# A change to a kernel

A Trainium2 kernel in raw Bass. Each change is traced through the code before it is run; then its result is given, and at the end why.

## The kernel

This version passes the check below. Parts that the changes do not touch are left out, as marked.

~~~python
from contextlib import ExitStack
import numpy as np
import concourse.bass as bass
from concourse import mybir
F32 = mybir.dt.float32
F32R = mybir.dt.float32r
ALU = mybir.AluOpType
ACT = mybir.ActivationFunctionType
AX = mybir.AxisListType
B, C, HH, WW = 32, 64, 16, 16
N = HH * WW
P = 128
Q = B // 2
NT = Q * 2 * 2
# ... lines 15 to 18 left out
G = 4
# ... lines 20 to 36 left out
def stage_norm(nc, sem, A, K, Xc, xn, wqkv, brow, rows2, wproj, rowk, sely, epsv, T):
    with ExitStack() as st:
        def sb(name, shape, dt=F32):
            return st.enter_context(nc.sbuf_tensor(name, shape, dt))
# ... lines 41 to 226 left out
def stage_qkv(nc, sem, A, K, xn, wqkv, brow, rows2, rowk, sely, mask, bp, epsv, T, QKf, V, FM, S):
    with ExitStack() as st:
        def sb(name, shape, dt=F32):
            return st.enter_context(nc.sbuf_tensor(name, shape, dt))
# ... lines 231 to 394 left out
def stage_attend(nc, sem, A, K, Xc, QKf, V, FM, wproj, mask, bp, X, WR, XD, zeros, zeroed, weights_in):
    with ExitStack() as st:
        def sb(name, shape, dt=F32):
            return st.enter_context(nc.sbuf_tensor(name, shape, dt))
# ... lines 399 to 411 left out
        with nc.Block() as block:
            @block.sync
            def _(sp):
                load_weights(sp, A, "L2_ffn", WR, weights_in)
                sp.wait_ge(zeros_set, 1)
                for part in range(PARTS):
# ... lines 418 to 523 left out
class LayerNorm:
    def __init__(self, nc, sem, st, tag, X, out, done, room=None, sq=None):
        self.X, self.out, self.done = X, out, done
        self.xm = st.enter_context(nc.sbuf_tensor(tag + "xm", [P, Q, 2, 2 * C], F32))[:] if room is None else room
# ... lines 528 to 546 left out
    def center(self, dve, g):
        dve.wait_ge(self.mean_done, g + 1)
        dve.tensor_tensor(self.rows(self.xm, g), self.rows(self.X, g),
                          self.cols(self.mean, g).unsqueeze(2).to_broadcast([P, NT // G, C]),
                          ALU.add).then_inc(self.centered, 1)
# ... lines 552 to 565 left out
    def sum(self, dve, then, g):
        s = self.cols(self.mean, g)
        then(dve.tensor_reduce(s, self.rows(self.X, g), AX.X, ALU.add))
        dve.tensor_scalar(s, s, -1.0 / C, None, ALU.mult).then_inc(self.mean_done, 1)
    def variance(self, dve, then, g):
        s = self.cols(self.var, g)
        dve.wait_ge(self.squared, g + 1)
        then(dve.tensor_reduce(s, self.sq[:, g % 2].rearrange("p (r c) -> p r c", c=C), AX.X, ALU.add))
        dve.tensor_scalar(s, s, 1.0 / C, 1e-5, ALU.mult, ALU.add).then_inc(self.var_done, 1)
    def normalize(self, dve, then, g):
        dve.wait_ge(self.sd_done, g + 1)
        then(dve.reciprocal(self.cols(self.r, g), self.cols(self.var, g)))
        for o, i, r in self.out(g):
            ins = dve.tensor_tensor(o, i, r, ALU.mult)
        ins.then_inc(self.done, 1)
    def part_scalar_by_group(self, act, part):
        for g in (2 * part, 2 * part + 1):
            self.square(act, g)
            self.root(act, g)
    def part_vector_by_group(self, dve, then, part, rows):
        a, b = 2 * part, 2 * part + 1
        self.sum(dve, then, a)
        self.center(dve, a)
        rows()
        self.variance(dve, then, a)
        self.normalize(dve, then, a)
        self.sum(dve, then, b)
        self.center(dve, b)
        self.variance(dve, then, b)
        self.normalize(dve, then, b)
    def part_scalar(self, act, part):
        for g in (2 * part, 2 * part + 1):
            self.square(act, g)
        for g in (2 * part, 2 * part + 1):
            self.root(act, g)
    def part_vector(self, dve, then, part, more=lambda g: None):
        groups = (2 * part, 2 * part + 1)
        for step in (self.sum, lambda dve, then, g: self.center(dve, g), self.variance, self.normalize):
            for g in groups:
                step(dve, then, g)
        for g in groups:
            more(g)
    def vector(self, dve, then):
        for g in range(G + 3):
            if g < G:
                self.sum(dve, then, g)
            if 0 <= g - 2 < G:
                self.variance(dve, then, g - 2)
            if 0 <= g - 3 < G:
                self.normalize(dve, then, g - 3)
# ... lines 616 to 621 left out
def plain_norm_out(ln_of, xn):
    def out(g):
        ln, k = ln_of(), NT // G
        return [(ln.rows(ln.xm if xn is None else xn, g), ln.rows(ln.xm, g), ln.r[:, g * k:(g + 1) * k].unsqueeze(2).to_broadcast([P, k, C]))]
    return out
def stage_pool(nc, sem, A, K, X, LW):
    with ExitStack() as st:
        def sb(name, shape, dt=F32):
            return st.enter_context(nc.sbuf_tensor(name, shape, dt))
        ps = st.enter_context(nc.psum_tensor("p_ps", [P, 8, BANK], F32))
        H = sb("p_h", [P, Q, 2, 2 * C])
# ... lines 633 to 652 left out
        ln = LayerNorm(nc, sem, st, "p_", X, plain_norm_out(lambda: ln, H), normed)
        def by_batch(t, par):
            return t[:, :, par, :].rearrange("p q (b c) -> p c q b", b=2)
        with nc.Block() as block:
# ... lines 657 to 676 left out
            def _(pool):
                pool.memset(sw[:], 0.0).then_inc(zeroed, 1)
                pool.memset(wbd[:], 0.0).then_inc(zeroed, 1)
                ln.pool(pool)
# ... lines 681 to 707 left out
            def _(act):
                ln.scalar(act)
# ... lines 710 to 723 left out
            def _(dve):
                then = counter(dve, own_v)
                ln.vector(dve, then)
# ... lines 727 to 742 left out
                for par in range(2):
                    ins = dve.tensor_tensor_scan(s[:, par, 1:B + 1], ex[:, par, 0], ex[:, par, 1], 0.0,
                                                 ALU.mult, ALU.add)
                then(ins)
                then(dve.reciprocal(rs[:], s[:, :, 1:B + 1]))
                dve.tensor_tensor(co[:, :, 1, :], ex[:, :, 1, :], rs[:], ALU.mult)
                then(dve.tensor_tensor(co[:, :, 0, :], ex[:, :, 0, :], rs[:], ALU.mult))
                dve.tensor_tensor(co[:, :, 0, :], co[:, :, 0, :], s[:, :, 0:B], ALU.mult).then_inc(a_ready, 1)
                weigh(dve, 0)
                dve.wait_ge(weighed[0], 1)
                for par in range(2):
                    dve.wait_ge(spread, par + 1)
                    dve.wait_ge(weighed[par], 1)
                    dve.tensor_tensor_scan(BH[:, par], AE[:, par], BH[:, par], 0.0, ALU.mult, ALU.add
                                           ).then_inc(scanned, 1)
                add(dve, 1)
BS = 256
PARTS = 2
TH = NT // PARTS
UNIT = 2
SB = 4
BSB = BS // SB
NU = -(-(2 * TH * P // BS + E - 1) // UNIT)
NBLK = NU * UNIT
WC = 2 * HID + C
I32 = mybir.dt.int32
class Mixture:
    def __init__(self, nc, sem, kept, A, K, X, L, WR, XD, YD, GY):
        def sb(name, shape, dt=F32):
            return kept.enter_context(nc.sbuf_tensor(L + name, shape, dt))
        self.nc, self.A, self.K, self.X, self.L, self.WR, self.XD, self.YD = nc, A, K, X, L, WR, XD, YD
        self.mx = sb("mx", [P, PARTS, 6, TH])
        self.slot = sb("slot", [P, PARTS, 2, TH], I32)
# ... lines 776 to 781 stand in the diff
        self.g_loaded, self.normed = sems("gl", "nm")
        self.tr_mm, self.tr_ev, self.lg_mm, self.lg_out, self.exp_in, self.exp_out = sems("tm", "te", "lm", "lv", "xi", "xo")
        self.counted, self.ranked, self.owned, self.slotted = sems("cn", "rk", "ow", "sl")
        self.scattered = sems(*(f"sc{h}" for h in range(PARTS)))
        self.gathered = sems(*(f"ga{j}" for j in range(PARTS * 4)))
        self.ln = LayerNorm(nc, sem, kept, L, X, plain_norm_out(lambda: self.ln, None), self.normed, room=0, sq=0)
    def tiles_room(self, st, tag, parts):
        self.ln.xm = st.enter_context(self.nc.sbuf_tensor(self.L + tag + "xm", [P, len(parts) * Q // PARTS, 2, 2 * C], F32))[:]
        for part in parts:
            tiles = self.ln.xm.rearrange("p q a (b c) -> p (q a b) c", b=2)
            self.XN[part] = tiles[:, part % len(parts) * TH:(part % len(parts) + 1) * TH]
    def routing_room(self, st, tag, ps, sq=None, **lent):
        def sb(name, shape, dt=F32):
            if name in lent:
                return lent[name]
            return st.enter_context(self.nc.sbuf_tensor(self.L + tag + name, shape, dt))
        self.ps = ps
        self.ln.sq = sb("sq", [P, 2, QG * 4 * C])[:] if sq is None else sq
        self.XT = sb("xt", [P, 4, 4 * P])
        self.lg, self.key, self.one1 = sb("lg", [P, TH, E]), sb("key", [P, TH, E]), sb("one1", [P, TH, E])
        self.tot, self.cum, self.off = sb("tot", [P, E, TH], F32R), sb("cum", [P, E, TH]), sb("off", [P, E, TH])
        self.nbk = sb("nbk", [P, E, TH * P // BS])
        self.blk = sb("blk", [P, 4, E])
        self.own = sb("own", [P, NBLK, E])
        self.ownf = sb("ownf", [P, NBLK])
        self.slotf = sb("slotf", [P, TH])
    def blocks_room(self, st, sem):
        def sb(name, shape, dt=F32):
            return st.enter_context(self.nc.sbuf_tensor(self.L + name, shape, dt))
        def sems(*names):
            return [sem(self.L + n) for n in names]
        self.xb = sb("xb", [P, 4, SB * C])
        self.xc = sb("xc", [P, 2, 2, P])
# ... lines 815 to 828 left out
    def sync(self, sp):
        def load(n):
            part = n // NU
            if n % NU == 0:
                sp.wait_ge(self.scattered[part], 16 * 2 * TH)
            if n >= 4:
                sp.wait_ge(self.turned, n - 3)
            rows = self.XD[part].rearrange("(n p s) c -> n p (s c)", p=P, s=SB)
            sp.dma_start(self.xb[:, n % 4], rows[n % NU]).then_inc(self.x_in[n % 4], 16)
        def store(n):
            sp.wait_ge(self.y_out, n + 1)
            rows = self.YD[n // NU].rearrange("(n b p s h) c -> n s p b (h c)", b=UNIT, p=BSB, s=2, h=2)
            for s in range(2):
                sp.dma_start(rows[n % NU, s], self.yb[s * BSB:(s + 1) * BSB, n % 4].rearrange("p (b x) -> p b x", b=UNIT)
                             ).then_inc(self.stored[n % 4], 16)
        for part in range(PARTS):
            for n in range(NU + 4):
                if n < NU:
                    load(part * NU + n)
                if n >= 4:
                    store(part * NU + n - 4)
        for j in range(4):
            sp.wait_ge(self.stored[j], 32 * ((PARTS * NU + 3 - j) // 4))
    def scatter(self, pool, part):
        for k in range(2):
            pool.wait_ge(self.slotted, 2 * part + k + 1)
            for t in range(TH):
                pool.indirect_dma_start(self.XD[part], bass.IndirectOffsetOnAxis(self.slot[:, part, k, t:t + 1], 0),
                                        self.XN[part][:, t], None
                                        ).then_inc(self.scattered[part], 16)
    def gather(self, pool, part):
        if part < PARTS - 1:
            for j in range(4):
                pool.wait_ge(self.stored[j], 32 * (((part + 1) * NU + 3 - j) // 4))
        for t in range(TH):
            for k in range(2):
# ... lines 865 to 870 stand in the diff
            pe.wait_ge(self.normed, k // 2 + 1)
            if k >= 2:
                pe.wait_ge(self.tr_ev, k - 1)
            for u in range(4):
                i = 8 * (k % 4) + 2 * u
                ins = pe.transpose(ps[:, k % 2, u * P:(u + 1) * P],
                                   self.XN[part][:, i:i + 2].rearrange("p t c -> p (t c)"), K["ident"][:])
            ins.then_inc(self.tr_mm, 1)
        pe.wait_ge(self.g_loaded, 48)
        if part:
            pe.wait_ge(self.lg_out, part)
        for i in range(TH):
            pe.wait_ge(self.tr_ev, 4 * part + i // 8 + 1)
            half = slice(i % 2 * C, (i % 2 + 1) * C)
            ins = pe.matmul(ps[:, 2 + i % 2, i // 2 * E:(i // 2 + 1) * E],
                            self.XT[half, i // 8, i // 2 % 4 * P:(i // 2 % 4 + 1) * P], self.gw[half], start=True, stop=True)
        ins.then_inc(self.lg_mm, 1)
        between()
        pe.wait_ge(self.counted, part + 1)
        m = self.tot[:].rearrange("p e t -> p (e t)")
        pe.matmul(ps[:, 6, :], K["upper"][:], m, start=True, stop=True)
        pe.matmul(ps[:, 7, :], K["ones"][:], m, start=True, stop=True).then_inc(self.ranked, 1)
        pe.wait_ge(self.slotted, 2 * part + 2)
    def experts(self, eng, engine, n, b0, b1):
        if n % NU == 0:
            eng.wait_ge(self.owned, n // NU + 1)
        owners = self.owner[0:1, n // NU, n % NU * UNIT + b0:n % NU * UNIT + b1]
        _, found = self.nc.values_load_multi_w_load_instructions(owners, engines=[engine], min_val=0, max_val=E - 1)
        return found
    def stage(self, eng, engine, copy, n, b0, b1, done):
        found = self.experts(eng, engine, n, b0, b1)
        if n >= 3:
            eng.wait_ge(self.up, n - 2)
# ... lines 904 to 906 left out
    def tensor(self, pe):
# ... lines 908 to 916 left out
            pe.wait_ge(self.xc_out, n + 1)
            pe.wait_ge(self.w_act, n + 1)
            pe.wait_ge(self.w_dve, n + 1)
            if n >= 2:
                pe.wait_ge(self.prod, n - 1)
            for b in range(UNIT):
                for w in range(2):
                    for half in range(2):
                        rows = slice(half * C, (half + 1) * C)
                        ins = pe.matmul(ps[:, 2 + n % 2 * 2 + half, w * BS + b * P:w * BS + (b + 1) * P],
                                        self.wr[rows, n % 3, b, w * HID:(w + 1) * HID],
                                        self.xc[rows, n % 2, :, b * BSB:(b + 1) * BSB], start=True, stop=True)
            ins.then_inc(self.up, 1)
        def down(n, found):
            if n >= 2:
                pe.wait_ge(self.y_out, n - 1)
            pe.wait_ge(self.prod, n + 1)
            for b in range(UNIT):
                for half in range(2):
                    c0 = (2 * b + half) * C
                    ins = pe.matmul(ps[:, 6 + n % 2, c0:c0 + C], self.hid[:, n % 2, b, half],
                                    self.WR[:, bass.ds(found[b], 1), 2 * HID:WC], start=True, stop=True)
            ins.then_inc(self.down, 1)
        found = {}
        for part in range(PARTS):
            first, last = part * NU, (part + 1) * NU
            for n in range(first - 2, last):
                if n + 2 < last:
                    found[n + 2] = self.experts(pe, mybir.EngineType.PE, n + 2, 0, UNIT)
                    turn(n + 2)
                if first <= n + 1 < last:
                    up(n + 1)
                if n >= first:
# ... lines 950 to 956 stand in the diff
                act.wait_ge(self.lg_mm, part)
            act.copy(self.XT[:, k % 4], ps[:, k % 2, :]).then_inc(self.tr_ev, 1)
        between()
        act.wait_ge(self.exp_in, part + 1)
        act.activation(self.mx[:, part, 3], self.mx[:, part, 2], ACT.Exp).then_inc(self.exp_out, 1)
    def scalar(self, act):
        ps = self.ps
        def tokens(n):
            act.wait_ge(self.turned, n + 1)
            if n >= 2:
                act.wait_ge(self.up, n - 1)
            act.copy(self.xc[:, n % 2].rearrange("p s n -> p (s n)"), ps[:, n % 2, 0:2 * P]).then_inc(self.xc_out, 1)
        def silu(n):
            act.wait_ge(self.up, n + 1)
            if n >= 2:
                act.wait_ge(self.prod, n - 1)
            bank = 2 + n % 2 * 2
            act.activation(self.gate[:, n % 2], ps[:, bank:bank + 2, 0:BS], ACT.Silu).then_inc(self.silu, 1)
        for part in range(PARTS):
            first, last = part * NU, (part + 1) * NU
            for n in range(first - 2, last):
                if n + 2 < last:
                    tokens(n + 2)
                    self.stage(act, mybir.EngineType.Activation, act.copy, n + 2, 0, UNIT // 2, self.w_act)
                if first <= n + 1 < last:
                    silu(n + 1)
    def route_vector(self, dve, then, part, between=lambda: None):
        nc, ln, ps, K, mx = self.nc, self.ln, self.ps, self.K, self.mx
        full = [P, TH, E]
        lg, key, one1, blk = self.lg, self.key, self.one1, self.blk
# ... lines 987 to 993 stand in the diff
            return m[:, k].unsqueeze(2).to_broadcast(full)
        if part == 0:
            dve.wait_ge(self.g_loaded, 48)
        dve.wait_ge(self.lg_mm, part + 1)
        both = ps[:, 2:4, 0:TH // 2 * E].rearrange("p a (t e) -> p t a e", e=E)
        dve.tensor_tensor(lg[:].rearrange("p (t a) e -> p t a e", a=2), both,
                          self.gb[:].unsqueeze(1).unsqueeze(1).to_broadcast([P, TH // 2, 2, E]), ALU.add).then_inc(self.lg_out, 1)
        dve.wait_ge(self.lg_out, part + 1)
        for k, one in ((0, one1), (1, key)):
            then(dve.tensor_reduce(m[:, k], lg[:], AX.X, ALU.max))
            then(dve.tensor_tensor(key[:], lg[:], wide(k), ALU.is_equal))
            then(dve.scalar_tensor_tensor(out=key[:], in0=key[:], scalar=-64.0, in1=iota,
                                          op0=ALU.mult, op1=ALU.add))
            then(dve.tensor_reduce(m[:, 5], key[:], AX.X, ALU.min))
            if k == 1:
                dve.tensor_tensor(m[:, 2], m[:, 1], m[:, 0], ALU.subtract).then_inc(self.exp_in, 1)
            then(dve.tensor_tensor(one[:], key[:], wide(5), ALU.is_equal))
            if k == 0:
                then(dve.scalar_tensor_tensor(out=lg[:], in0=one1[:], scalar=-BIG, in1=lg[:],
                                              op0=ALU.mult, op1=ALU.add))
        dve.tensor_tensor(by_tile(self.tot[:]), one1[:], key[:], ALU.add).then_inc(self.counted, 1)
        dve.wait_ge(self.exp_out, part + 1)
        then(dve.tensor_scalar(m[:, 4], m[:, 3], 1.0, None, ALU.add))
        then(dve.reciprocal(m[:, 4], m[:, 4]))
        then(dve.tensor_tensor(m[:, 5], m[:, 3], m[:, 4], ALU.mult))
        dve.wait_ge(self.ranked, part + 1)
        flat = "p e t -> p (e t)"
        then(dve.tensor_tensor_scan(self.cum[:].rearrange(flat), K["reset"][:], ps[:, 7, :], 0.0,
                                    ALU.mult, ALU.add))
        n_e = self.cum[:, :, TH - 1:TH]
        nb = self.nbk.shape[2]
        then(dve.tensor_tensor(self.nbk[:], n_e.to_broadcast([P, E, nb]),
                               K["fill"][:, 0:nb].unsqueeze(1).to_broadcast([P, E, nb]), ALU.is_gt))
# ... lines 1027 to 1044 left out
    def vector(self, dve, then):
# ... lines 1046 to 1053 left out
                              ps[:, bank:bank + 2, BS:2 * BS].rearrange(parts, c=P), ALU.mult).then_inc(self.prod, 1)
        def result(n):
            dve.wait_ge(self.down, n + 1)
            if n >= 4:
                dve.wait_ge(self.stored[n % 4], 32 * (n // 4))
            dve.tensor_copy(self.yb[:, n % 4], ps[:, 6 + n % 2, 0:SB * C]).then_inc(self.y_out, 1)
        def weights(n):
            self.stage(dve, mybir.EngineType.DVE, dve.tensor_copy, n, UNIT // 2, UNIT, self.w_dve)
        for part in range(PARTS):
            first, last = part * NU, (part + 1) * NU
            for n in range(first, first + 2):
                weights(n)
            product(first)
            for n in range(first, last):
                if n + 2 < last:
                    weights(n + 2)
                if n + 1 < last:
                    product(n + 1)
                result(n)
    def combine(self, dve, then, part):
        for j in range(4):
            self.combine_quarter(dve, then, part, j)
    def combine_quarter(self, dve, then, part, j):
        TQ = TH // 4
        dve.wait_ge(self.gathered[part * 4 + j], 16 * 2 * TQ)
        t0 = part * TH + j * TQ
        x = self.X[:].rearrange("p q a (b c) -> p (q a b) c", b=2)[:, t0:t0 + TQ]
        for k in range(2):
            y = self.GY[part][:, k, j * TQ:(j + 1) * TQ]
            share = self.mx[:, part, 4 + k, j * TQ:(j + 1) * TQ].unsqueeze(2).to_broadcast([P, TQ, C])
            then(dve.tensor_tensor(y, y, share, ALU.mult))
            then(dve.tensor_tensor(x, x, y, ALU.add))
def stage_mixture(nc, sem, mix, first, ready, weights_in):
# ... lines 1087 to 1093 stand in the diff
            def _(sp):
                if not first:
                    mix.load_gate(sp)
                mix.sync(sp)
            @block.gpsimd
            def _(pool):
                pool.wait_ge(*ready)
                for part in range(first, PARTS):
                    mix.scatter(pool, part)
                for part in range(PARTS - 1):
                    mix.gather(pool, part)
            @block.tensor
            def _(pe):
                for part in range(first, PARTS):
                    mix.route_tensor(pe, part)
                pe.wait_ge(*weights_in)
                mix.tensor(pe)
            @block.scalar
            def _(act):
                for part in range(first, PARTS):
                    mix.route_scalar(act, part)
                act.wait_ge(*weights_in)
                mix.scalar(act)
            @block.vector
            def _(dve):
                then = counter(dve, mix.own_v)
                for part in range(first, PARTS):
                    mix.route_vector(dve, then, part)
                dve.wait_ge(*weights_in)
                mix.vector(dve, then)
                if not first:
                    for j in range(3):
                        mix.combine_quarter(dve, then, 0, j)
# ... lines 1127 to 1140 left out
def stage_linear(nc, sem, A, K, X, WR, weights_in, LW, mix, mix_next):
    SCALE = 1.0 / 8.0
    BC = 4
    NC3 = B // BC
    KP = NC3 // PARTS
    BP = B // PARTS
    HP = H3 // 2
    with ExitStack() as st:
        def sb(name, shape, dt=F32):
            return st.enter_context(nc.sbuf_tensor("l_" + name, shape, dt))
        ps = st.enter_context(nc.psum_tensor("l_ps", [P, 8, BANK], F32))
        xn = sb("xn", [P, B // PARTS, 2, C])
        xT = sb("xT", [P, B // PARTS, P])
        sx = sb("sx", [P, B])
        pwb = sb("pwb", [P, H3, 2, C])
        twin = sb("twin", [P, C])
        wraw, praw, pbias, bq, bv, lb = (LW[n] for n in ("wraw", "praw", "pbias", "bq", "bv", "lb"))
        ls = sb("ls", [P, 1])
        gain = sb("gain", [P, HP, B])
        vg = sb("vg", [P, 2, 2, HP, BC * P])
        oT = sb("oT", [P, 2, BC, 2, 2, HP, 16])
        own_v, normed, w_ready = (sem("l_" + n) for n in ("ov", "nm", "wr"))
        xt_mm, xt_ev, g_mm, sx_ready = (sem("l_" + n) for n in ("xm", "xe", "gm", "sx"))
        v_mm, v_ev, o_mm, o_ev, t_mm, t_ev = (sem("l_" + n) for n in ("vm", "ve", "om", "oe", "tm", "te"))
        def out(g):
            k = NT // G
            pairs = []
            for par in range(2):
                src = ln.xm[:, g % 2 * QG:(g % 2 + 1) * QG, par, :].rearrange("p q (b c) -> p q b c", b=2)
                dst = xn[:, g % 2 * 2 * QG:(g % 2 + 1) * 2 * QG, par, :].rearrange("p (q b) c -> p q b c", b=2)
                r = ln.r[:, g * k:(g + 1) * k].rearrange("p (q a b) -> p q a b", a=2, b=2)[:, :, par, :]
                pairs.append((dst, src, r.unsqueeze(3).to_broadcast([P, QG, 2, C])))
            return pairs
        ln = LayerNorm(nc, sem, st, "l_", X, out, normed,
                       room=xT[:].rearrange("p b n -> p (b n)").rearrange("p (q a c) -> p q a c", a=2, c=2 * C))
# ... lines 1176 to 1182 stand in the diff
        with nc.Block() as block:
            @block.sync
            def _(sp):
                mix_next.load_gate(sp)
                load_weights(sp, A, "L3_ffn", WR, weights_in)
            @block.gpsimd
            def _(pool):
                mix.gather(pool, PARTS - 1)
                mix_next.scatter(pool, 0)
            @block.tensor
            def _(pe):
                def channel_major(k):
                    pe.wait_ge(normed, k // 2 + 1)
                    if k >= 2:
                        pe.wait_ge(xt_ev, k - 1)
                    for u in range(4):
                        ins = pe.transpose(ps[:, k % 2, u * P:(u + 1) * P],
                                           xn[:, (4 * k + u) % BP].rearrange("p a c -> p (a c)"), K["ident"][:])
                    ins.then_inc(xt_mm, 1)
                def sums(part):
                    pe.wait_ge(w_ready, 4)
                    pe.wait_ge(sx_ready, part + 1)
                    for h in range(HP):
                        ins = pe.matmul(ps[:, 7, h * BP:(h + 1) * BP], wraw[:, 0, h].rearrange("p a c -> p (a c)"),
                                        sx[:, part * BP:(part + 1) * BP], start=True, stop=True)
                    ins.then_inc(g_mm, 1)
                def value(k, h):
                    n = k * HP + h
                    if n >= 2:
                        pe.wait_ge(v_ev, 2 * (n - 1))
                    if k % KP == 0 and h == 0:
                        pe.wait_ge(xt_ev, k + KP)
                    for par in range(2):
                        rows = slice(par * C, (par + 1) * C)
                        pe.matmul(ps[:, n % 2 * 2 + par, :], wraw[rows, 1, h].rearrange("p a c -> p (a c)"),
                                  xT[rows, BC * (k % KP):BC * (k % KP + 1)].rearrange("p b n -> p (b n)"),
# ... lines 1219 to 1230 left out
                def turn(k, step):
                    b, par = step // 2, step % 2
                    if step == 0:
                        pe.wait_ge(o_ev, 4 * (k + 1))
                        if k >= 2:
                            pe.wait_ge(t_ev, 2 * (k - 1))
# ... lines 1237 to 1240 left out
                def tokens(part):
                    for k in range(part * KP, (part + 1) * KP):
                        channel_major(k)
                def next_tokens():
                    pe.wait_ge(mix_next.tr_ev, 4)
                    tokens(1)
                tokens(0)
                for part in range(PARTS):
                    sums(part)
                    for k in range(part * KP - 1, (part + 1) * KP + 1):
                        for step in range(H3):
                            if k + 1 < (part + 1) * KP and step % 2 == 0:
                                value(k + 1, step // 2)
                            if part * KP <= k < (part + 1) * KP:
                                project(k, step)
                            if k - 1 >= part * KP:
                                turn(k - 1, step)
                    if part == 0:
                        pe.wait_ge(v_ev, KP * HP * 2)
                        pe.wait_ge(o_ev, 4 * KP)
                        pe.wait_ge(t_ev, 2 * KP)
                        mix_next.route_tensor(pe, 0)
                        next_tokens()
            @block.scalar
            def _(act):
                def out_rows(k):
                    act.wait_ge(o_mm, k + 1)
                    if k >= 2:
                        act.wait_ge(t_mm, k - 1)
                    elif k == 0:
                        act.wait_ge(w_ready, 4)
                    for a in range(2):
                        rows = slice(a * C, (a + 1) * C)
                        src = ps[rows, 4 + k % 2, :].rearrange("p (h b m a) -> p a h b m", h=HP, b=BC, a=2)
                        for par in range(2):
                            act.activation(oT[rows, k % 2, :, par, a].rearrange("p b h m -> p h b m"),
                                           src[:, par], ACT.Identity, bias=pbias[rows]).then_inc(o_ev, 1)
                def tokens(part):
                    if part:
                        ln.part_scalar(act, part)
                    else:
                        ln.part_scalar_by_group(act, part)
                    for k in range(part * KP, (part + 1) * KP):
                        act.wait_ge(xt_mm, k + 1)
                        for u in range(2):
                            ins = act.copy(xT[:, 4 * (k % KP) + 2 * u:4 * (k % KP) + 2 * u + 2].rearrange("p b (j m) -> p b j m", j=4),
                                           ps[:, k % 2, 2 * u * P:2 * (u + 1) * P].rearrange("p (b m j) -> p b j m", b=2, j=4))
                        ins.then_inc(xt_ev, 1)
                tokens(0)
# ... lines 1290 to 1295 stand in the diff
            @block.vector
            def _(dve):
                then = counter(dve, own_v)
                def prepare():
                    dve.memset(oT[:], 0.0).then_inc(w_ready, 1)
                    then(dve.memset(pwb[:], 0.0))
                    for k in range(2):
                        rows = slice(k * C, (k + 1) * C)
                        dve.tensor_copy(pwb[rows, :, k, :], praw[rows]).then_inc(w_ready, 1)
                    dve.tensor_tensor(twin[:], K["ident"][:, 0:C], K["ident"][:, C:P], ALU.add).then_inc(w_ready, 1)
                    then(dve.tensor_reduce(ls[:], lb[:], AX.X, ALU.add))
                    then(dve.tensor_scalar(ls[:], ls[:], SCALE, None, ALU.mult))
                    then(dve.tensor_scalar(bq[:], bq[:], float(N), None, ALU.mult))
                def gains(part):
                    b = slice(part * BP, (part + 1) * BP)
                    dve.wait_ge(xt_ev, (part + 1) * KP)
                    dve.tensor_reduce(sx[:, b], xT[:], AX.X, ALU.add).then_inc(sx_ready, 1)
                    dve.wait_ge(g_mm, part + 1)
                    then(dve.tensor_tensor(gain[:, :, b], ps[:, 7, 0:HP * BP].rearrange("p (h b) -> p h b", b=BP),
                                           bq[:].unsqueeze(2).to_broadcast([P, HP, BP]), ALU.add))
                    then(dve.tensor_scalar(gain[:, :, b], gain[:, :, b], ls[:], None, ALU.mult))
                def value(k, h):
                    n = k * HP + h
                    if k >= 2 and h == 0:
                        dve.wait_ge(o_mm, k - 1)
                    for par in range(2):
                        dve.wait_ge(v_mm, 2 * n + par + 1)
                        dve.scalar_tensor_tensor(
                            out=vg[:, k % 2, par, h].rearrange("p (b n) -> p b n", b=BC),
                            in0=ps[:, n % 2 * 2 + par, :].rearrange("p (b n) -> p b n", b=BC), scalar=bv[:, h:h + 1],
                            in1=gain[:, h, BC * k:BC * (k + 1)].unsqueeze(2).to_broadcast([P, BC, P]),
                            op0=ALU.add, op1=ALU.mult).then_inc(v_ev, 1)
                def residual(k):
                    dve.wait_ge(t_mm, k + 1)
                    for u in range(2):
                        x = X[:, 2 * k + u].rearrange("p a (b c) -> p b a c", b=2)
# ... lines 1332 to 1338 stand in the diff
                        prepare()
                    else:
                        mix_next.route_vector(dve, then, 0, last_rows)
                        ln.part_vector(dve, then, 1)
                    gains(part)
                    for k in range(part * KP, (part + 1) * KP):
                        for h in range(HP):
# ... lines 1346 to 1353 stand in the diff
        Y = st.enter_context(nc.sbuf_tensor("o_y", [P, Q, N], F32))
        mm, ev, stored, added = (sem("o_" + n) for n in ("mm", "ev", "st", "ad"))
        out_v = out.rearrange("(q b) c y w -> (b c) q (y w)", b=2)
        with nc.Block() as block:
            @block.gpsimd
            def _(pool):
                mix.gather(pool, PARTS - 1)
            @block.tensor
            def _(pe):
                for k in range(Q // 2):
                    if k >= 4:
                        pe.wait_ge(ev, k - 3)
                    pe.wait_ge(added, 4 * (k + 1))
                    for u in range(4):
                        ins = pe.transpose(ps[:, k % 4, u * P:(u + 1) * P], X[:, 2 * k + u // 2, u % 2, :], K["ident"][:])
                    ins.then_inc(mm, 1)
            def move(eng, copy, k):
                eng.wait_ge(mm, k + 1)
                copy(Y[:, 2 * k:2 * k + 2].rearrange("p q (n a) -> p q a n", a=2),
                     ps[:, k % 4, :].rearrange("p (q a n) -> p q a n", q=2, a=2)).then_inc(ev, 1)
            @block.scalar
            def _(act):
                for k in range(Q // 2):
                    move(act, act.copy, k)
            @block.vector
            def _(dve):
                then = counter(dve, added)
                for part in range(PARTS):
                    mix.combine(dve, then, part)
            @block.sync
            def _(sp):
                for k in range(Q // 2):
                    sp.wait_ge(ev, k + 1)
                    sp.dma_start(out_v[:, 2 * k:2 * k + 2, :], Y[:, 2 * k:2 * k + 2, :]).then_inc(stored, 16)
                sp.wait_ge(stored, 16 * (Q // 2))
def build(nc, A, out):
    with ExitStack() as ctx:
        def sb(name, shape, dt=F32):
            return ctx.enter_context(nc.sbuf_tensor(name, shape, dt))
# ... lines 1393 to 1400 left out
        X = sb("X", [P, Q, 2, 2 * C])
        K = {"ident": sb("ident", [P, P]), "iota": sb("iota", [P, NBLK]),
             "fill": sb("fill", [P, TH * P // BS]), "reset": sb("reset", [P, E * TH]),
             "upper": sb("upper", [P, P], F32R), "ones": sb("ones", [P, P], F32R)}
        XD = [nc.dram_tensor(f"blocks_x{h}", (NBLK * BS, C), F32, kind="Internal").ap() for h in range(PARTS)]
        YD = [nc.dram_tensor(f"blocks_y{h}", (NBLK * BS, C), F32, kind="Internal").ap() for h in range(PARTS)]
        zeroed, weights_in = nc.alloc_semaphore(name="zeroed"), nc.alloc_semaphore(name="weights_in")
        with ExitStack() as st:
            def tmp(name, shape, dt=F32):
                return st.enter_context(nc.sbuf_tensor(name, shape, dt))
            Xc = tmp("Xc", [P, Q, N])
            wproj = tmp("wproj", [P, 2, C])
            mask, bp = tmp("mask", [P, P]), tmp("bproj", [P, 2, C])
            FM = tmp("FM", [P, Q, 2, 2 * C])
            V = tmp("V", [P, Q, 2, 2 * C + 4])
            QKf = tmp("QKf", [P, Q, 2, 4 * C])
            with ExitStack() as st2:
                xn = st2.enter_context(nc.sbuf_tensor("xn0", [P, Q, N], F32))
                wqkv = st2.enter_context(nc.sbuf_tensor("wqkv", [P, 3, 2, C], F32))
                brow = st2.enter_context(nc.sbuf_tensor("brow", [P, 3, 2, C], F32R))
                rows2 = st2.enter_context(nc.sbuf_tensor("rows2", [P, P], F32R))
                T = st2.enter_context(nc.sbuf_tensor("bands", [P, 2, 2 * HD, P], F32))
                sely = st2.enter_context(nc.sbuf_tensor("sely", [KS * WW, 2, 31 * 8], F32))
                rowk = st2.enter_context(nc.sbuf_tensor("rowk", [KS * WW, HD, 2, 8], F32))
                epsv = st2.enter_context(nc.sbuf_tensor("epsv", [P, C], F32))
                stage_norm(nc, sem, A, K, Xc, xn, wqkv, brow, rows2, wproj, rowk, sely, epsv, T)
                stage_qkv(nc, sem, A, K, xn, wqkv, brow, rows2, rowk, sely, mask, bp, epsv, T, QKf, V, FM,
                          S=X[:].rearrange("p (g q) a c -> p g (q a c)", g=2))
            WR = ctx.enter_context(nc.sbuf_tensor("WR", [P, E, WC], F32, side="right"))
            zeros = ctx.enter_context(nc.sbuf_tensor("zeros", [P, 4 * P], F32, side="right"))
            stage_attend(nc, sem, A, K, Xc, QKf, V, FM, wproj, mask, bp, X, WR, XD, zeros, zeroed, weights_in)
        reuse()
        LW = {name: sb("lw_" + name, [P] + shape) for name, shape in (
            ("wraw", [2, H3 // 2, 2, C]), ("praw", [H3, C]), ("pbias", [1]), ("bq", [H3 // 2]), ("bv", [H3 // 2]), ("lb", [32]))}
        stage_pool(nc, sem, A, K, X, LW)
        GY = [sb(f"gy{part}", [P, 2, TH, C]) for part in range(PARTS)]
        mix1 = Mixture(nc, sem, ctx, A, K, X, "L2_ffn", WR, XD, YD, GY)
# ... lines 1438 to 1443 stand in the diff
        stage_mixture(nc, sem, mix2, 1, (zeroed, 16 * PARTS), (weights_in, 160))
        reuse(keep=mix2.gathered)
        stage_out(nc, sem, K, X, out, mix2)
def shape_constants():
    pos = np.zeros((5, 4, P), np.float32)
    for r in range(P):
        for j in range(4):
            n = (r % C) * 4 + j
            jj, ii = np.float32(n % WW) / np.float32(WW - 1), np.float32(n // WW) / np.float32(HH - 1)
            pos[:, j, r] = (jj, ii, np.float32(1) - jj, np.float32(1) - ii, 1)
    pairs = np.kron(np.eye(P // 2), np.full((2, 2), 0.5)).astype(np.float32)
    mask = np.kron(np.eye(2), np.kron(np.ones((HD, HD)), np.eye(NH))).astype(np.float32)
    selx = np.zeros((KS, KS, WW, KS, WW), np.float32)
    for dy in range(KS):
        for ix in range(WW):
            for jx in range(WW):
                if 0 <= jx - ix + KS // 2 < KS:
                    selx[dy, jx - ix + KS // 2, ix, dy, jx] = 1
    sely = np.zeros((KS, WW, 2, 2 * HH - 1, WW // 2), np.float32)
    for dy in range(KS):
        for jx in range(WW):
            sely[dy, jx, jx % 2, dy - KS // 2 + HH - 1, jx // 2] = 1
    return {
        "k_pos": pos, "k_pairs": pairs, "k_mask": mask, "k_ident": np.eye(P, dtype=np.float32),
        "k_selx": selx.reshape(KS * KS, WW, KS * WW), "k_sely": sely.reshape(KS * WW, 2, -1),
        "k_iota": np.tile(np.arange(NBLK, dtype=np.float32), (P, 1)),
        "k_fill": np.tile(np.arange(TH * P // BS, dtype=np.float32) * BS, (P, 1)),
        "k_reset": np.tile((np.arange(E * TH) % TH > 0).astype(np.float32), (P, 1)),
        "k_upper": np.triu(np.ones((P, P), np.float32), 1),
    }
_INS = ['x', 'L0_conv_W', 'L0_conv_b', 'L1_conv_Wq', 'L1_conv_bq', 'L1_conv_Wkv', 'L1_conv_bkv', 'L1_conv_Wproj',
        'L1_conv_bproj', 'L1_conv_dwc_w', 'L1_conv_dwc_b', 'L1_conv_scale_param', 'L2_attn_fc_w', 'L2_attn_fc_b',
        'L2_attn_score_w', 'L2_ffn_gate_w', 'L2_ffn_gate_b', 'L2_ffn_w1', 'L2_ffn_w2', 'L2_ffn_w3', 'L3_attn_qkv_w',
# ... lines 1477 to 1491 left out
~~~

## The check

Each version is built for the chip and then run in the instruction-level simulator with its race detector on. The run must end, and the outputs must be finite and agree with the reference within bounds. A version can fail by a data race, a semaphore race, a deadlock, NaN or inf, wrong values, a read of memory that it has not written, or a refusal by the build. The simulator fills memory that was never written with NaN and refuses most reads of bytes that still belong to an earlier tile.

## Change 1, to the kernel above

~~~diff
--- before.py
+++ after.py
@@ -776,6 +776,7 @@
         self.owner = sb("owner", [P, PARTS, NBLK], I32)
         self.gw, self.gb = sb("gw", [P, E]), sb("gb", [P, E])
         self.XN = [None] * PARTS
+        self.normed_in_linear = ()
         self.GY = GY
         def sems(*names):
             return [sem(L + n) for n in names]
@@ -865,6 +866,20 @@
                 pool.indirect_dma_start(self.GY[part][:, k, t], None, self.YD[part],
                                         bass.IndirectOffsetOnAxis(self.slot[:, part, k, t:t + 1], 0)
                                         ).then_inc(self.gathered[part * 4 + t // (TH // 4)], 16)
+    def norm_scalar(self, act, part):
+        self.ln.part_scalar_by_group(act, part)
+    def norm_first(self, dve, then, part):
+        self.ln.sum(dve, then, 2 * part)
+        self.ln.center(dve, 2 * part)
+    def norm_second(self, dve, then, part):
+        self.ln.variance(dve, then, 2 * part)
+        self.ln.normalize(dve, then, 2 * part)
+    def norm_last(self, dve, then, part):
+        g = 2 * part + 1
+        self.ln.sum(dve, then, g)
+        self.ln.center(dve, g)
+        self.ln.variance(dve, then, g)
+        self.ln.normalize(dve, then, g)
     def route_tensor(self, pe, part, between=lambda: None):
         ps, K = self.ps, self.K
         for k in range(4 * part, 4 * part + 4):
@@ -950,7 +965,8 @@
                     down(n, found.pop(n))
     def route_scalar(self, act, part, between=lambda: None):
         ln, ps = self.ln, self.ps
-        ln.part_scalar(act, part)
+        if part not in self.normed_in_linear:
+            ln.part_scalar(act, part)
         for k in range(4 * part, 4 * part + 4):
             act.wait_ge(self.tr_mm, k + 1)
             if part:
@@ -987,7 +1003,8 @@
         iota = K["iota"][:, 0:E].unsqueeze(1).to_broadcast(full)
         def by_tile(t):
             return t.rearrange("p e t -> p t e")
-        ln.part_vector(dve, then, part)
+        if part not in self.normed_in_linear:
+            ln.part_vector(dve, then, part)
         between()
         m = mx[:, part]
         def wide(k):
@@ -1087,7 +1104,8 @@
     with ExitStack() as st:
         ps = st.enter_context(nc.psum_tensor(mix.L + "ps", [P, 8, BANK], F32))
         mix.blocks_room(st, sem)
-        mix.tiles_room(st, "m", range(first, PARTS))
+        if not first:
+            mix.tiles_room(st, "m", range(PARTS))
         mix.routing_room(st, "m", ps[:])
         with nc.Block() as block:
             @block.sync
@@ -1176,7 +1194,7 @@
         def lend(t, a, b):
             return t[:, a * TH * E:(a + 1) * TH * E].rearrange("p (x y) -> p x y", x=b)
         vgf = vg[:].rearrange("p k a h n -> p (k a h n)")
-        mix_next.tiles_room(st, "l", range(1))
+        mix_next.normed_in_linear = range(PARTS)
         mix_next.routing_room(st, "l", ps[:], sq=ln.sq,
                               **{name: lend(vgf, k, TH) for k, name in enumerate(("lg", "key", "one1"))},
                               **{name: lend(vgf, k + 3, E) for k, name in enumerate(("cum", "off"))})
@@ -1290,6 +1308,7 @@
                 for part in range(PARTS):
                     for k in range(part * KP, (part + 1) * KP):
                         out_rows(k)
+                    mix_next.norm_scalar(act, part)
                     if part == 0:
                         mix_next.route_scalar(act, 0)
                         tokens(1)
@@ -1332,7 +1351,8 @@
                         t = ps[:, 6 + k % 2, u * 4 * C:(u + 1) * 4 * C].rearrange("p (b a c) -> p b a c", b=2, a=2)
                         dve.tensor_tensor(x, x, t, ALU.add).then_inc(t_ev, 1)
                 def last_rows():
-                    mix.combine(dve, then, PARTS - 1)
+                    mix.combine_quarter(dve, then, PARTS - 1, 2)
+                    mix.combine_quarter(dve, then, PARTS - 1, 3)
                 for part in range(PARTS):
                     if part == 0:
                         ln.part_vector_by_group(dve, then, 0, lambda: mix.combine_quarter(dve, then, 0, 3))
@@ -1346,8 +1366,13 @@
                             value(k, h)
                         if k % KP >= 2:
                             residual(k - 2)
+                        if part == 0 and k in (1, 2):
+                            mix.combine_quarter(dve, then, PARTS - 1, k - 1)
+                    mix_next.norm_first(dve, then, part)
                     residual((part + 1) * KP - 2)
+                    mix_next.norm_second(dve, then, part)
                     residual((part + 1) * KP - 1)
+                    mix_next.norm_last(dve, then, part)
 def stage_out(nc, sem, K, X, out, mix):
     with ExitStack() as st:
         ps = st.enter_context(nc.psum_tensor("o_ps", [P, 4, BANK], F32))
@@ -1438,6 +1463,7 @@
         stage_mixture(nc, sem, mix1, 0, (zeroed, 16 * PARTS), (weights_in, 80))
         reuse(keep=mix1.gathered)
         mix2 = Mixture(nc, sem, ctx, A, K, X, "L3_ffn", WR, XD, YD, GY)
+        mix2.tiles_room(ctx, "l", range(PARTS))
         kept = list(used)
         stage_linear(nc, sem, A, K, X, WR, weights_in, LW, mix1, mix2)
         reuse(keep=[s for s in kept if s not in mix1.gathered])
~~~

### Trace

Step 1. The hunks, in order.
- Mixture init: new attribute `normed_in_linear = ()`.
- New methods `norm_scalar`, `norm_first`, `norm_second`, `norm_last`. They act on `self.ln`, so on X, `xm`, `sq`, and `mean_done`, `centered`, `squared`, `var_done`, `sd_done`, `normed`.
- `route_scalar` and `route_vector`: the norm is skipped for parts listed in `normed_in_linear`.
- `stage_mixture`: `tiles_room` only when `not first`.
- `stage_linear`: `tiles_room(st, "l", range(1))` goes; `normed_in_linear = range(PARTS)`.
- ScalarE of linear: `mix_next.norm_scalar(act, part)` after the `out_rows` loop.
- VectorE of linear: `last_rows` keeps quarters 2 and 3; quarters 0 and 1 move to k = 1, 2 of part 0; the norm pieces go around the last two residuals.
- `build`: `mix2.tiles_room(ctx, "l", range(PARTS))`.

Step 2. Tile room. With `parts = range(2)` the tile is `[P, 16, 2, 128]` F32, 16 KiB per partition, where linear and the second mixture each held 8 KiB. `XN[0] = tiles[:, 0:32]` and `XN[1] = tiles[:, 32:64]`. The growth is 8 KiB in each stage, and the total cannot be formed because sizes such as E, HID and part of the mixture's rooms are in lines left out. `rows` is also left out, so its indexing of the larger `xm` cannot be checked. XN is written by `normalize` in place, and lives in `ctx`, so part 1's tiles survive into `stage_mixture`, where `scatter(pool, 1)` and `route_tensor(pe, 1)` read them.

Step 3. Semaphores across the stage change. mix2 is created before `kept = list(used)`, and the `reuse` after `stage_linear` keeps everything in `kept` but mix1's `gathered`, so mix2's `normed` is kept. In the second mixture PE waits `normed >= k // 2 + 1` for k = 4..7, that is 3 and 4; linear's norm brings it to 4. Those waits close.

Step 4. Could the new order hang? Part 0, ScalarE: `out_rows(0..3)`, then square(0), root(0), square(1), root(1). `out_rows(3)` needs `o_mm >= 4` and `t_mm >= 2`. VectorE supplies `value(3, h)` before `norm_first`, so PE's project(3) can run. `norm_second` waits `squared >= 1`, met after `out_rows(3)`. `residual(2)` waits `t_mm >= 3`; `turn(2)` waits `t_ev >= 2`, which residual(0) gave at k = 2. `residual(3)` waits `t_mm >= 4`; `turn(3)` waits `o_ev >= 16` and `t_ev >= 4`, given by `out_rows(3)` and residual(1). `norm_last` meets square(1), next on ScalarE. No cycle appears in the printed lines.

Step 5. Moved combines. At k = 1 and 2 of part 0, `combine_quarter(.., 1, 0)` and `(.., 1, 1)` wait `gathered[4]` and `gathered[5]`, fed by `mix.gather(pool, 1)`, the first work on Pool in linear, with no wait inside for the last part. They write X tiles 32..47, so q 8..11, while residuals of part 0 touch q 0..7. Their writes are under `then`. `ln.part_vector(dve, then, 1)` comes after quarters 2 and 3 in `last_rows`. Nothing is lost there.

Step 6. Shared `sq`. `routing_room(.., sq=ln.sq)` gives the mixture norm the same squares as linear's own norm. Linear's part 0 variance reads are finished before `normed`, hence before the transposes, values and `out_rows` that precede `norm_scalar(act, 0)` on ScalarE. Linear's part 1 squares come after `route_scalar(act, 0)`, which waits `exp_in >= 1`, signalled by VectorE after the mixture's part 0 norm. The borrowing holds.

Step 7. Which X rows does each norm piece read? NT = 16·2·2 = 64, G = 4, so a group is 16 tiles, four q: group 0 is q 0..3, group 1 q 4..7. `residual(k)` writes `X[:, 2 * k + u]`: residual(0) q 0, 1; residual(1) q 2, 3; residual(2) q 4, 5; residual(3) q 6, 7. By value, `norm_first(0)` before residual(2) finds its rows issued: at k = 2 the loop issues residual(0), at k = 3 residual(1). Program order is right, so stale sums are not built into the arithmetic.

Step 8. Is that order enforced by completion? The VectorE stream at the end of part 0 is: `value(3, h)` for the last h; residual(1), which is `dve.wait_ge(t_mm, 2)` and two `dve.tensor_tensor(x, x, t, ALU.add).then_inc(t_ev, 1)`; the `k in (1, 2)` branch is false at k = 3; the loop ends; `norm_first` issues `dve.tensor_reduce(s, self.rows(self.X, g), AX.X, ALU.add)` with g = 0. Between the add into `X[:, 3]` and the reduce reading q 3 no wait stands. `sum` has no wait before its reduce, and `then` receives an instruction already issued, so it acts after it.

Step 9. Does another engine close it? The evidence that residual(1) has finished is `t_ev >= 4`. Its printed waiter is PE in `turn(3)`, and VectorE learns of that through `t_mm >= 4`, waited in residual(3), two pieces after `norm_first`. The last wait before the reduce is `t_mm >= 2`, about turn(1), which says nothing of the add itself. Before the change the first mixture sum came after residual(3), so group 0 was covered by that PE chain, and group 1's reduce stood behind the `then` of group 0's reduce. The change removes the cover.

Step 10. Does VectorE queue order suffice? The Trainium skill's VectorE page says that the drain between two Vector instructions does not make a same-engine read-after-write safe: with no semaphore between consecutive instructions, the tail of what the first wrote was read stale. The kernel itself waits at such places, for example `then_inc(self.lg_out, 1)` followed by `dve.wait_ge(self.lg_out, part + 1)`. The access in step 8 is an unordered write and read of SBUF.

Step 11. The other trips. `norm_last(0)` issues sum(1) over q 4..7 directly after residual(3) added into q 6, 7, with no wait either. In part 1, residual(5) writes q 10, 11 and sum(2) reads q 8..11 right behind it; residual(7) and sum(3) repeat it. Four places, all the same shape. Inside a group, `center` follows `mean_done` and a `then`, which is ordered.

Step 12. Weighing. The tile room, semaphores, combines, `sq` and progress raise no fault in the printed lines. The residual adds into X followed at once by the mixture norm's reduce are unordered on every schedule, first at residual(1) against sum(0) in part 0. Space is a lesser doubt. The forecast is a data race on X within VectorE.

Verdict before the run: it fails with a data race (chance of passing: 10 in 100).

### Result

The version failed with a data race.

~~~text
RaceCondition: Single-core race (core 0)
READ(X) without proper synchronization with prior op WRITE(X) which is DVE instruction #584, but this READ is only synchronized with DVE instructions through #579.
Prior Instruction I-9163 : DVE TensorTensor wait:S[l_tm]>=2 out=[dt.float32@X_set+512:[[4096, 128], [64, 2], [128, 2], [1, 64]]] in=[dt.float32@X_set+512:[[4096, 128], [64, 2], [128, 2], [1, 64]], dt.float32@l_ps_set+3584:[[4096, 128], [1, 256]]] op=AluOpType.add  update:S[l_te]++1
Current Instruction I-9165 : DVE TensorReduce out=[dt.float32@L3_ffns1_set:[[64, 128], [1, 16]]] in=[dt.float32@X_set:[[4096, 128], [64, 16], [1, 64]]] op=AluOpType.add axis=AxisListType.X  update:S[l_ov]++1
~~~

## Trying a fix

Steps 8 and 11 name it: I-9163 is residual(1)'s first add (`l_tm>=2`, X at 512), I-9165 is sum(0); synchronization reaches #579, the add is #584. VectorE must wait on `t_ev` before `norm_first` and `norm_last`, in both parts.

~~~diff
--- before.py
+++ after.py
@@ -1369,8 +1369,10 @@
                         if part == 0 and k in (1, 2):
                             mix.combine_quarter(dve, then, PARTS - 1, k - 1)
+                    dve.wait_ge(t_ev, 2 * ((part + 1) * KP - 2))
                     mix_next.norm_first(dve, then, part)
                     residual((part + 1) * KP - 2)
                     mix_next.norm_second(dve, then, part)
                     residual((part + 1) * KP - 1)
+                    dve.wait_ge(t_ev, 2 * (part + 1) * KP)
                     mix_next.norm_last(dve, then, part)
 def stage_out(nc, sem, K, X, out, mix):
~~~

Each `residual` raises `t_ev` by two, so the waits ask for 4 and 8, then 12 and 16, all signalled by adds already issued; they cannot hang. Later increments follow each wait in VectorE order. The build had completed, so space is settled. What remains is a second race hidden behind the first, likely around the shared `sq` or the left-out `square` and `rows` lines, which the printed order does not suggest. Chance of passing: 87 in 100.

The patched version passed the check.

The run confirms that waiting on `t_ev` at both places ends the race and hides no second one; the patched version was not run on a chip. It cures the fault: each wait asks for just the residual adds that the next sums need. The whole change stays, and the printed code shows no further place to mend. No run tested the `norm_last` hunk alone, so its need rests on the code.

## Why change 1 failed

The rule comes from the message and the Trainium skill's VectorE page: queue order alone does not make a read-after-write between two VectorE instructions safe. Before the change, PE's `t_ev` wait in `turn(3)`, passed on by `t_mm`, covered group 0, and the `then` after group 0's reduce covered group 1. Chip harm is unclear: the page measures stale reads, but says one intervening instruction removes them, and this reduce reaches q 3 only last.

The trace in hindsight. Step 8 decided it, with step 9 naming the lost cover; both hold but for one count. The message names the add into q 2, where step 8 names q 3; both belong to residual(1) and stand unordered before the same reduce. A count in step 9 is off: `residual(3)` is the third call after `norm_first`, behind `residual(2)` and `norm_second`, not two pieces after it. Steps 2 and 3 rested on the left-out `rows` and `used`; step 10 left out the page's remark that one intervening instruction removes staleness. Step 11's three further places were not reported, since the run stopped at the first, but the waits at 8, 12 and 16 in the patched version cover them. Its pass also settles, for the simulator, the doubts over space, `rows` on the larger `xm`, and progress.

To carry over. When a reader is moved up directly behind a writer on the same VectorE queue, look for an explicit drain or a wait that shows the write to be complete: on the writer's own count, on the count of a later compute instruction in that queue, or on another engine's count that is raised only after that engine has waited for the write. A wait on another engine's count may cover only earlier writes.
